# A change to a kernel

A Trainium2 kernel in raw Bass. Each change is traced through the code before it is run; then its result is given, and at the end why.

## The inputs

From the reference program:

~~~python
kernel_name = 'mk_flamingo_gated_d4_seqx_r4_a23e6f'
~~~

The reference program's inputs, by name, type and shape:

~~~text
x: float32 [8, 256, 256]
ctx_1024: float32 [8, 256, 256]
mask_BxS2_bf1: bool [8, 256]
g_xattn: float32 [4]
g_ffn: float32 [4]
L0_ffn_w_gate: float32 [704, 256]
L0_ffn_w_up: float32 [704, 256]
L0_ffn_w_down: float32 [256, 704]
L1_xattn_Wq: float32 [256, 1024]
L1_xattn_Wk: float32 [256, 1024]
L1_xattn_Wv: float32 [256, 1024]
L1_xattn_Wo: float32 [1024, 256]
L1_xattn_bo: float32 [256]
L1_ffn_gate_W: float32 [8, 256]
L1_ffn_w1_e: float32 [8, 256, 1024]
L1_ffn_w3_e: float32 [8, 256, 1024]
L1_ffn_w2_e: float32 [8, 1024, 256]
L1_ffn_w1_s: float32 [8, 256, 128]
L1_ffn_w3_s: float32 [8, 256, 128]
L1_ffn_w2_s: float32 [8, 128, 256]
L2_xattn_W_out: float32 [256, 256]
L2_xattn_b_out: float32 [256]
L2_ffn_w_gate: float32 [768, 256]
L2_ffn_w_up: float32 [768, 256]
L2_ffn_w_down: float32 [256, 768]
L3_ffn_w_gate: float32 [1024, 256]
L3_ffn_w_up: float32 [1024, 256]
L3_ffn_w_down: float32 [256, 1024]
~~~

## The kernel

This version passes the check below. Parts that the changes do not touch are left out, as marked.

~~~python
from contextlib import ExitStack
import concourse.bass as bass
from concourse import mybir
P = 128
F32 = mybir.dt.float32
F32R = mybir.dt.float32r
BF16 = mybir.dt.bfloat16
U32 = mybir.dt.uint32
I32 = mybir.dt.int32
I16 = mybir.dt.int16
U16 = mybir.dt.uint16
U8 = mybir.dt.uint8
# ... lines 13 to 15 left out
B, S, D = 8, 256, 256
TILES = B * S // P
KD = D // P
# ... lines 19 to 24 left out
        self.sem, self.per = sem, per
# ... lines 26 to 33 left out
class Core:
    def __init__(self, nc, ctx):
        self.nc, self.ctx, self.carriers = nc, ctx, 0
    def sb(self, name, shape, dt=F32):
        return self.ctx.enter_context(self.nc.sbuf_tensor(name, shape, dt))
    def sem(self, name):
        return self.ctx.enter_context(self.nc.semaphore(name))
# ... lines 41 to 51 left out
class Stage:
# ... lines 53 to 59 left out
    def sb(self, name, shape, dt=F32):
        return self.ctx.enter_context(self.nc.sbuf_tensor(f"{self.name}_{name}", shape, dt))
    def ps(self, name, shape, dt=F32):
        return self.ctx.enter_context(self.nc.psum_tensor(f"{self.name}_{name}", shape, dt))
    def sem(self, name):
        self.sems.append(self.nc.alloc_semaphore(f"{self.name}_{name}"))
        return self.sems[-1]
# ... lines 67 to 80 left out
def schedule(eng, n, steps):
    most = max(lag for lag, _ in steps)
    def turn(u, par):
        for lag, step in steps:
            if not isinstance(u, int) or 0 <= u - lag < n:
                step(u - lag, (par - lag) % 2)
    first = most + 2 + most % 2
# ... lines 88 to 100 left out
class Norm:
    def __init__(self, core, st, slots=2):
        self.core, self.nc, self.slots = core, core.nc, slots
# ... lines 104 to 118 left out
    def gpsimd_rstd(self, pool, t, par):
        nc = self.nc
        pool.wait_ge(self.var_ready, t + 1)
        nc.gpsimd.tensor_tensor(self.rstd[:, par:par + 1], self.mv[:, par, 1:2], self.core.eps[:, :],
                                ALU.add).then_inc(self.eps_added, 1)
# ... lines 124 to 135 left out
    def gpsimd_rstd_two(self, pool, t):
        nc, s = self.nc, t % self.slots
        pool.wait_ge(self.var_ready, t + 2)
        nc.gpsimd.tensor_tensor(self.rstd[:, s:s + 2], self.mv[:, s:s + 2, 1],
                                self.core.eps[:, :].broadcast_to([P, 2]), ALU.add).then_inc(self.eps_added, 2)
        pool.wait_ge(self.eps_added, t + 2)
        nc.gpsimd.tensor_tensor(self.rstd[:, s:s + 2], self.rstd[:, s:s + 2],
                                self.core.minus_half[:, :].broadcast_to([P, 2]), ALU.pow).then_inc(self.rstd_ready, 2)
# ... lines 144 to 162 left out
class Walk:
# ... lines 164 to 190 left out
    def loop(self, i, per):
        each = [len(range(k, per, self.banks.n)) for k in range(self.banks.n)]
        before = [b + c for b, c in zip(self.base, self.count)]
# ... lines 194 to 198 left out
class KeysValues:
    PER = 8
# ... lines 201 to 208 left out
        core.c_list = nc.dram_tensor("turned_context", [B, P, KD, S], F32, kind="Internal").ap()
        self.c_list = core.c_list
        st = Stage(nc, ctx, "kv")
# ... lines 212 to 221 left out
        self.last = {}
# ... lines 223 to 236 left out
        self.last[bank] = u
# ... lines 238 to 276 left out
    def all_stored(self, sp):
        sp.wait_ge(self.c_stored, 16 * B)
        for j in range(self.RING):
            sp.wait_ge(self.stored[j], 16 * ((self.ALL - self.PER) // self.RING))
KV_FAST = 11
KV_WEIGHTS = 16
def stage_fast_attention(nc, core, ins):
# ... lines 284 to 286 left out
    with ExitStack() as ctx:
        first = Norm(core, Stage(nc, ctx, "load"), 4)
        st = Stage(nc, ctx, "fa")
# ... lines 290 to 323 left out
        def _(pe):
# ... lines 325 to 333 left out
            def score(b):
                pe.wait_ge(first.done, 2 * b + 2)
# ... lines 336 to 465 left out
class Fp4:
# ... lines 467 to 469 left out
    def __init__(self, nc, st, name, width, once=False):
# ... lines 471 to 480 left out
        self.step = st.sem(f"{name}_step")
# ... lines 482 to 512 left out
    def round_up(self, dve, n):
        dve.wait_ge(self.step, n * self.STEPS + 7)
        self.nc.vector.scalar_tensor_tensor(self.up[:, :], self.above[:, :], self.HALF_MAGIC, self.a[:, :],
                                            ALU.add, ALU.add).then_inc(self.step, 1)
    def round_down(self, dve, n):
        dve.wait_ge(self.step, n * self.STEPS + 8)
        self.nc.vector.scalar_tensor_tensor(self.down[:, :], self.above[:, :], self.HALF_MAGIC, self.up[:, :],
                                            ALU.add, ALU.subtract).then_inc(self.step, 1)
# ... lines 521 to 530 left out
        st = Stage(nc, ctx, "f4n")
# ... lines 532 to 548 left out
def stage_fp4_ffn(nc, core, ins):
# ... lines 550 to 554 left out
    HALF = FF // 2
# ... lines 556 to 892 left out
def stage_cross_attention(nc, core, ins):
    HEADS, DH = 16, 64
# ... lines 895 to 900 left out
    with ExitStack() as ctx:
        st = Stage(nc, ctx, "ca")
# ... lines 903 to 1083 left out
        def _(dve):
            wm, wt = Walk(main, dve), Walk(turned, dve)
            dve.wait_ge(kv.small_in, 32)
            nc.vector.tensor_scalar(mask_add[:, :, :].rearrange("p b s -> p (b s)"), mask8[:, :], -1.0, -NEG,
                                    ALU.add, ALU.mult).then_inc(mask_ready, 1)
# ... lines 1089 to 1145 left out
        def _(pool):
            pool.wait_ge(bias_ready, 1)
            with pool.Fori(0, TILES) as t:
                nc.gpsimd.tensor_tensor(core.x[:, t, :], core.x[:, t, :], bias[:, :], ALU.add).then_inc(bias_added, 1)
# ... lines 1150 to 1152 left out
        st = Stage(nc, ctx, "nw")
# ... lines 1154 to 1160 left out
class LocalParts:
    DH, RT = 16, 4
    def __init__(self, nc, core, ins, ctx):
        self.nc, self.ins, self.core = nc, ins, core
        st = Stage(nc, ctx, "lp")
        self.const, self.loaded = core.next_weights.local_const, core.next_weights.local_in
# ... lines 1167 to 1169 left out
        self.own = st.sb("own", [P, 2])
        self.ones = st.sb("ones", [P, 2, 2, self.DH])
# ... lines 1172 to 1175 left out
    def gpsimd_constants(self, pool):
        nc, const, RT, DH, W = self.nc, self.const, self.RT, self.DH, 64
        R = P // RT
        own, ones, masks = self.own, self.ones, self.masks
        nc.gpsimd.memset(own[:, :], 1.0).then_inc(const, 1)
        nc.gpsimd.memset(ones[:, :, :, :], 0.0).then_inc(const, 1)
        nc.gpsimd.memset(masks[:, :, :, :], 0.0).then_inc(const, 1)
        pool.wait_ge(const, 3)
        for h in range(2):
            nc.gpsimd.memset(ones[:, h, h, :], 1.0).then_inc(const, 1)
        for r in range(RT):
            part = own[R * r:R * (r + 1), :]
            nc.gpsimd.affine_select(out=part, in_=part, compare_op=ALU.is_ge, fill=0.0, base=0,
                                    pattern=[[-DH, 2]], channel_multiplier=1).then_inc(const, 1)
            pool.wait_ge(const, 6 + 2 * r)
            nc.gpsimd.affine_select(out=part, in_=part, compare_op=ALU.is_ge, fill=0.0, base=DH - 1,
                                    pattern=[[DH, 2]], channel_multiplier=-1).then_inc(const, 1)
        for h in range(2):
            pool.wait_ge(const, 13 + h)
            half = masks[h * W:(h + 1) * W, :, :, :]
            nc.gpsimd.affine_select(out=half, in_=half, compare_op=ALU.is_ge, fill=NEG, base=W,
                                    pattern=[[0, 2], [0, 4], [-1, P]], channel_multiplier=1).then_inc(const, 1)
        pool.wait_ge(const, 15)
        nc.gpsimd.memset(masks[:, 0, 0:KD, 0:W], NEG).then_inc(const, 1)
        nc.gpsimd.tensor_copy(self.ident16[:, :], self.core.ident[:, :]).then_inc(const, 1)
    def wait_constants(self, eng):
        eng.wait_ge(self.const, 17)
def stage_moe(nc, core, ins):
    E = ins["L1_ffn_gate_W"].shape[0]
    F = ins["L1_ffn_w1_e"].shape[2]
    TOP = 2
# ... lines 1207 to 1214 left out
    next_w = core.next_weights
    BLOCK, WMAX = 32, 7.0
    INT_FT = next_w.int_wdT.shape[1]
# ... lines 1218 to 1223 stand in the diff
    y_list = nc.dram_tensor("moe_y_list", [ROWS, D], F32, kind="Internal").ap()
    with ExitStack() as ctx:
        st = Stage(nc, ctx, "me")
        norm = Norm(core, st)
        slot = st.sb("slot", [P, TILES, TOP], U32)
        gate = st.sb("gate", [P, TILES, TOP])
        shared_gate = st.sb("shared_gate", [P, 1])
        table = st.sb("table", [1, E + 1], I32)
        gw = st.sb("gw", [E, D])
        gwT = st.sb("gwT", [P, KD, E])
        xT = st.sb("xT", [P, KD, TILES * P])
        zeros = st.sb("zeros", [P, D])
        logits, shifted = st.sb("logits", [P, TILES, E]), st.sb("shifted", [P, TILES, E])
        top_logit = st.sb("top_logit", [P, TILES])
        ex, total, rtotal = st.sb("ex", [P, TILES, E]), st.sb("total", [P, TILES]), st.sb("rtotal", [P, TILES])
        prob = st.sb("prob", [P, TILES, E])
        best, where = st.sb("best", [P, TILES, 8]), st.sb("where", [P, TILES, 8], U32)
        expert = st.sb("expert", [P, TILES, TOP])
        iota_i, iota_e = st.sb("iota_i", [P, E], I32), st.sb("iota_e", [P, E])
        chosen = st.sb("chosen", [P, TOP, TILES, E])
        both = st.sb("both", [P, TILES, E], BF16)
        before = st.sb("before", [P, P], BF16)
        ones = st.sb("ones", [P, P], BF16)
        ranks, sums = st.sb("ranks", [P, TILES, E]), st.sb("tile_sums", [P, TILES, E])
        scan = st.sb("scan", [P, 5, TILES, E])
        tiles = st.sb("tiles", [P, 4, E])
        starts = st.sb("starts", [P, 5, E + 1])
        place = st.sb("place", [P, 3, TILES, E])
        picked, slot_f = st.sb("chosen_place", [P, TOP, TILES, E]), st.sb("slot_f", [P, TILES, TOP])
        rows = st.sb("rows", [P, BUFS, TOP, D])
# ... lines 1254 to 1263 left out
        ps_x, ps_y, ps_l, ps_r = (st.ps(n, [P, 512]) for n in ("ps_x", "ps_y", "ps_l", "ps_r"))
        gw_in, ws_in, w_in = st.sem("gw_in"), st.sem("ws_in"), [st.sem(f"w_in{j}") for j in range(2)]
        const, cleared = st.sem("const"), st.sem("cleared")
        gw_ps, gw_ready, turned, xT_ready = (st.sem(n) for n in ("gw_ps", "gw_ready", "turned", "xT_ready"))
        logits_ps, shifted_ready, exp_done = (st.sem(n) for n in ("logits_ps", "shifted_ready", "exp_done"))
        both_ready, counts_ps, slots_ready = (st.sem(n) for n in ("both_ready", "counts_ps", "slots_ready"))
        scattered, steps = st.sem("scattered"), Chain(st.sem("steps"), 200)
# ... lines 1271 to 1296 left out
        def _(sp):
# ... lines 1298 to 1307 left out
            def segment(e, e_next):
                lo, hi = bound(sp, e), bound(sp, e + 1)
                behind = nc.s_assert_within(lo + 1, 1, LAST)
                sp.wait_ge(x_ps, behind)
# ... lines 1312 to 1324 left out
            sp.wait_ge(const, 1)
            sp.dma_start(x_list.rearrange("(t p) d -> p t d", p=P),
                         zeros[:, :].unsqueeze(1).broadcast_to([P, LAST + 1, D])).then_inc(cleared, 16)
            sp.dma_start(y_list[TOP * TILES * P:ROWS, :].rearrange("(t p) d -> p t d", p=P),
                         zeros[:, :].unsqueeze(1).broadcast_to([P, E + 1, D])).then_inc(cleared, 16)
# ... lines 1330 to 1335 left out
            sp.wait_ge(scattered, 16 * TILES * TOP)
# ... lines 1337 to 1346 left out
        def _(pe):
            def nothing(at):
# ... lines 1349 to 1369 left out
            def early(t, turn=nothing):
                for c in range(2):
                    if t >= 1:
                        pe.wait_ge(h_ready[c], t)
                    gate_up(c, w13s, xT[:, :, t * P:(t + 1) * P], (gate_ps, up_ps), turn)
                if t >= 1:
                    pe.wait_ge(y_read, t)
                pe.wait_ge(h_ready[0], t + 1)
                down(0, w2s)
                turn(4)
                pe.wait_ge(h_ready[1], t + 1)
                down(1, w2s).then_inc(y_ps, 1)
                turn(5)
# ... lines 1383 to 1393 left out
            def late(i):
# ... lines 1395 to 1410 left out
            def turn_int(w, at):
                if at >= sizes[w]:
                    return
                if at == 0:
                    pe.wait_ge(int_ready, w + 1)
                g = first_part[w] + at
                if g >= 2:
                    pe.wait_ge(next_copied, g - 1)
# ... lines 1419 to 1424 stand in the diff
                    pe.wait_ge(xT_ready, n - 3)
                for kt in range(KD):
                    for m in range(2):
# ... lines 1428 to 1431 left out
            for kt in range(KD):
                last = nc.tensor.transpose(ps_l[:, kt * E:(kt + 1) * E], gw[:, kt * P:(kt + 1) * P],
                                           core.ident[0:E, 0:E])
            last.then_inc(gw_ps, 1)
            pe.wait_ge(gw_ready, 1)
            for t in range(TILES):
                pe.wait_ge(xT_ready, t // 2 + 1)
                for kt in range(KD):
                    last = nc.tensor.matmul(ps_l[:, t * E:(t + 1) * E], xT[:, kt, t * P:(t + 1) * P], gwT[:, kt, :],
                                            start=(kt == 0), stop=(kt == KD - 1))
            last.then_inc(logits_ps, 1)
            pe.wait_ge(ws_in, 16 * (2 * KD + 1))
            for t in range(EARLY):
# ... lines 1445 to 1458 stand in the diff
            with pe.Fori(0, E // 2) as i:
                segment(2 * i, 0, i * 48 + 48)
                segment(2 * i + 1, 1, i * 48 + 48)
            end = bound(pe, E)
# ... lines 1463 to 1465 left out
            for i in range(LATE):
                late(i)
        @block.scalar
        def _(act):
# ... lines 1470 to 1477 left out
            nc.scalar.activation(gwT[:, :, :].rearrange("p k e -> p (k e)"), ps_l[:, 0:KD * E], ACT.Copy
# ... lines 1479 to 1522 left out
        def _(dve):
# ... lines 1524 to 1528 left out
            def add_shared(t, filled, n, done):
                dve.wait_ge(filled, n)
                nc.vector.scalar_tensor_tensor(core.x[:, t, :], ps_y[:, 0:D], shared_gate[:, :], core.x[:, t, :],
                                               ALU.mult, ALU.add).then_inc(done, 1)
            def nothing():
                pass
            def early(t, between=nothing, behind=nothing):
                multiply(0, 2 * t + 1, silu_done, up_ps, h_ready)
                between()
                multiply(1, 2 * t + 2, silu_done, up_ps, h_ready)
                behind()
                add_shared(t, y_ps, t + 1, y_read)
# ... lines 1541 to 1547 left out
            def add_rows(t):
# ... lines 1549 to 1551 left out
                dve.wait_ge(rows_in[t % BUFS], 16 * TOP * (t // BUFS + 1))
                ch.link(nc.vector.scalar_tensor_tensor(core.x[:, t, :], rows[:, t % BUFS, 0, :], gate[:, t, 0:1],
                                                       core.x[:, t, :], ALU.mult, ALU.add))
                nc.vector.scalar_tensor_tensor(core.x[:, t, :], rows[:, t % BUFS, 1, :], gate[:, t, 1:2],
                                               core.x[:, t, :], ALU.mult, ALU.add).then_inc(x_done, 1)
# ... lines 1557 to 1580 left out
            def shift_logits():
                dve.wait_ge(const, 4)
# ... lines 1583 to 1585 left out
                link(nc.vector.tensor_copy(logits[:, :, :].rearrange("p t e -> p (t e)"), ps_l[:, 0:TILES * E]))
# ... lines 1587 to 1589 left out
            def choose_experts():
                dve.wait_ge(exp_done, 1)
                link(nc.vector.tensor_reduce(total[:, :], ex[:, :, :], AX.X, ALU.add))
# ... lines 1593 to 1600 left out
                link(nc.vector.tensor_scalar(gate[:, :, :], best[:, :, 0:TOP], core.tg[:, 5:6], 1.0 - ALPHA,
                                             ALU.mult, ALU.mult))
                link(nc.vector.tensor_copy(expert[:, :, :], where[:, :, 0:TOP]))
                for j in range(TOP):
                    link(nc.vector.tensor_tensor(chosen[:, j, :, :], wide(expert[:, :, j]),
                                                 iota_e[:, :].unsqueeze(1).broadcast_to([P, TILES, E]), ALU.is_equal))
                nc.vector.tensor_tensor(both[:, :, :], chosen[:, 0, :, :], chosen[:, 1, :, :], ALU.add
                                        ).then_inc(both_ready, 1)
            def scan_counts():
                dve.wait_ge(counts_ps, 1)
                link(nc.vector.tensor_copy(ranks[:, :, :].rearrange("p t e -> p (t e)"), ps_r[:, 0:TILES * E]))
                link(nc.vector.tensor_copy(sums[:, :, :].rearrange("p t e -> p (t e)"), ps_r[:, TILES * E:2 * TILES * E]))
                link(nc.vector.tensor_copy(scan[:, 0, :, :], sums[:, :, :]))
                for k in range(4):
                    d = 1 << k
# ... lines 1616 to 1622 stand in the diff
                link(nc.vector.tensor_scalar(tiles[:, 2, :], tiles[:, 1, :], MAGIC, 1.0, ALU.subtract, ALU.max))
                link(nc.vector.memset(starts[:, 0, 0:1], 0.0))
                link(nc.vector.tensor_copy(starts[:, 0, 1:E + 1], tiles[:, 2, :]))
                for k in range(4):
                    d = 1 << k
                    link(nc.vector.tensor_copy(starts[:, k + 1, 0:d], starts[:, k, 0:d]))
                    link(nc.vector.tensor_tensor(starts[:, k + 1, d:E + 1], starts[:, k, d:E + 1],
# ... lines 1630 to 1635 stand in the diff
                                                    float(P), place[:, 1, :, :], ALU.mult, ALU.add))
                for j in range(TOP):
                    link(nc.vector.tensor_tensor(picked[:, j, :, :], chosen[:, j, :, :], place[:, 2, :, :], ALU.mult))
# ... lines 1639 to 1651 stand in the diff
            int_max(0)
            early(4, lambda: int_scale(0), lambda: divide_and_round(0))
            int_multiply(0)
            int_max(1)
            early(5, lambda: int_scale(1), lambda: divide_and_round(1))
            int_multiply(1)
            int_max(2)
            early(6, lambda: int_scale(2), lambda: divide_and_round(2))
            int_multiply(2)
            early(7)
            early(8)
            end = bound(dve, E)
# ... lines 1664 to 1681 left out
        def _(pool):
            nc.gpsimd.memset(zeros[:, :], 0.0).then_inc(const, 1)
            nc.gpsimd.memset(ones[:, :], 1.0).then_inc(const, 1)
            nc.gpsimd.memset(before[:, :], 0.0).then_inc(const, 1)
            nc.gpsimd.iota(iota_i[:, :], pattern=[[1, E]], base=0, channel_multiplier=0).then_inc(const, 1)
            pool.wait_ge(const, 4)
            nc.gpsimd.affine_select(out=before[:, :], in_=before[:, :], compare_op=ALU.is_ge, fill=1.0,
                                    base=0, pattern=[[-1, P]], channel_multiplier=1).then_inc(const, 1)
            core.local.gpsimd_constants(pool)
# ... lines 1691 to 1696 stand in the diff
                        in_=core.xn[:, t, :], in_offset=None).then_inc(scattered, 16)
            pool.wait_ge(scattered, 16 * TILES * TOP)
            pool.wait_ge(listed_out, 1)
            for t in range(TILES):
# ... lines 1701 to 1703 left out
                for j in range(TOP):
# ... lines 1705 to 1712 left out
def stage_local_attention(nc, core, ins):
    HEADS, W = 16, 64
    DH = D // HEADS
    PAIRS = HEADS // 2
    RT = 4
# ... lines 1718 to 1723 left out
    with ExitStack() as ctx:
        st = Stage(nc, ctx, "la")
        norm = Norm(core, st)
        lp = core.local
        wo, bias, ident16, masks, own, ones = lp.wo, lp.bias, lp.ident16, lp.masks, lp.own, lp.ones
# ... lines 1729 to 1770 left out
        def nothing(*_):
# ... lines 1772 to 2002 left out
def int_gate_first(nc, core, ins, wT, wdT, scal, magic, gate, up, tern):
# ... lines 2004 to 2012 left out
    with ExitStack() as ctx:
        st = Stage(nc, ctx, "ig")
# ... lines 2015 to 2043 left out
        summed, reduced, clipped, bits = st.sem("summed"), st.sem("reduced"), st.sem("clipped"), Chain(st.sem("bits"), 8)
# ... lines 2045 to 2212 left out
        def _(dve):
# ... lines 2214 to 2251 left out
            def bit_sum(w):
                dve.wait_ge(w_in[w], 16)
                nc.vector.tensor_reduce(part[:, w:w + 1], nat[:, w, :], AX.X, ALU.add, apply_absolute_value=True
                                        ).then_inc(summed, 1)
# ... lines 2256 to 2342 left out
        def _(pool):
            nc.gpsimd.tensor_copy(ident16[:, :], core.ident[:, :]).then_inc(ident_ready, 1)
            pool.wait_ge(summed, 3)
# ... lines 2346 to 2352 left out
def stage_scan(nc, core, ins):
    TB, TG = 16, 4
    NBLK, NG = S // TB, S // TG
# ... lines 2356 to 2360 left out
    with ExitStack() as outer:
        y_all = Stage(nc, outer, "sc").sb("y_all", [P, KD, B, S])
        with ExitStack() as ctx:
            keep = Stage(nc, ctx, "sk")
            p0 = keep.sb("p0", [P, KD, B, S])
            gm = keep.sb("gm", [P, PAIRS, B, TB])
            gb, first_in = keep.sb("gb", [P, 2, TB // TG, B, TG, 2 * TG]), keep.sem("first_in")
# ... lines 2368 to 2372 left out
def load_gram(sp, gd, gm, b, n):
    TB = 16
    rows = gd[b, 0:S * S].rearrange("(k s t) -> s k t", s=TB, t=S)
    return sp.dma_start(gm[b:P:B, gram_pair(n, 0):gram_pair(n, n) + 1, b, :], rows[:, 0:n + 1, TB * n:TB * (n + 1)])
def scan_products(nc, core, ins, gd, band, p0, gm, gb, first_in, LR, TB, TG):
    NG = S // TG
    RING = B
    with ExitStack() as ctx:
        st = Stage(nc, ctx, "sp")
# ... lines 2382 to 2391 left out
        def _(sp):
# ... lines 2393 to 2400 left out
            for b in range(B):
                sp.wait_ge(g_out[b % 2], 16 * (b // 2 + 1))
                rows = gd[b, :].rearrange("(n r) -> n r", n=NG)[:, 0:TG * S].rearrange("n (i t) -> n i t", t=S)
                sp.dma_start(band[0:NG - 1, b, :, :], rows[0:NG - 1, :, 0:2 * TG]).then_inc(band_out[b % 2], 16)
                sp.dma_start(band[NG - 1, b, :, 0:TG], rows[NG - 1, :, 0:TG]).then_inc(band_out[b % 2], 16)
# ... lines 2406 to 2451 left out
        def _(act):
            def front(b):
# ... lines 2454 to 2463 left out
            front(0)
            front(1)
            for b in range(B):
                back(b)
                if b + 2 < B:
                    front(b + 2)
        @block.vector
        def _(dve):
            for b in range(B):
                dve.wait_ge(products, b + 1)
                nc.vector.tensor_scalar(p0[:, :, b:b + 1, :].rearrange("p h o t -> p (h o) t"), ps_p[:, b % 2, :, :],
                                        1.0, None, ALU.mult).then_inc(p0_ready, 1)
def scan_steps(nc, core, gd, band, p0, gm, gb, first_in, y_all, LR, TB, TG):
    NBLK, NG = S // TB, S // TG
    PER = TB // TG
# ... lines 2479 to 2485 stand in the diff
        v = st.sb("v", [P, C, S])
        nq = st.sb("nq", [P, 2, C])
        adds = st.sb("adds", [P, 2, C, 2 * TG])
        left = st.sb("left", [P, 2, C, 2 * TG])
        far = st.sb("far", [P, C, TG])
        az = st.sb("az", [P, 2, C, 1 + TG])
        ra = st.sb("ra", [P, C])
        z = st.sb("z", [P, 2, KD, TG, B])
        zT = st.sb("zT", [P, NBLK, KD, P])
        ps_z = [st.ps(f"ps_z{j}", [P, 512]) for j in range(2)]
        acc = [st.ps(f"acc{j}", [P, KD, 512]) for j in range(2)]
# ... lines 2497 to 2501 left out
        minus_mean, rstd, offset = st.sb("minus_mean", [P, B]), st.sb("rstd", [P, B]), st.sb("offset", [P, B])
        ident_scaled, f_ps, f_read = st.sem("ident_scaled"), st.sem("f_ps"), st.sem("f_read")
        mean_ready, squared, front = st.sem("mean_ready"), st.sem("squared"), Chain(st.sem("front"), 3)
# ... lines 2505 to 2511 stand in the diff
            return ap.rearrange("p (h b) -> p h b", b=B) if len(ap.shape) == 2 else ap.rearrange(
                "p (h b) t -> p h b t", b=B)
        @block.sync
        def _(sp):
            def load_band(k):
                groups = band.rearrange("n b i c -> n (b i c)")
                full = PER if k < NBLK - 1 else PER - 1
                sp.dma_start(gb[:, k % 2, 0:full, :, :, :].rearrange("p g b i c -> p (g b i c)"),
                             groups[PER * k:PER * k + full, :].rearrange("n r -> (n r)").partition_broadcast(P)
                             ).then_inc(gb_in[k % 2], 16)
                if full < PER:
                    sp.dma_start(gb[:, k % 2, full, :, :, 0:TG],
                                 band[NG - 1, :, :, 0:TG].partition_broadcast(P)).then_inc(gb_in[k % 2], 16)
# ... lines 2525 to 2527 left out
            for k in range(2, NBLK):
                for b in range(B):
                    load_gram(sp, gd, gm, b, k).then_inc(gm_in[k], 16)
                sp.wait_ge(v_ready, TB * (k - 1) + 1)
                load_band(k)
        @block.scalar
        def _(act):
            nc.scalar.activation(scaled_ident, core.ident[:, :], ACT.Copy, scale=core.tg[:, 3:4]).then_inc(ident_scaled, 1)
            nc.scalar.preload_act_table(ACT.Sigmoid)
            def front_join(j):
# ... lines 2538 to 2540 left out
            def front_square(j):
# ... lines 2542 to 2544 left out
            def front_norm(j):
                act.wait_ge(front.sem, front.per * (j + 1))
# ... lines 2547 to 2556 stand in the diff
                nc.scalar.activation(y_all[:, :, :, t], by_batch(v[:, :, t]), ACT.Sigmoid).then_inc(y_ready, 1)
                if m < SENT:
                    if i == 0 and m >= 2:
                        act.wait_ge(z_ready, m - 1)
                    nc.scalar.activation(az[:, m % 2, :, 1 + i], v[:, :, t], ACT.Sigmoid).then_inc(yz_ready, 1)
                if i == 1 and 0 < m <= SENT:
                    k, g = divmod(m - 1, PER)
                    rows = slice(32 * g, 32 * (g + 1))
# ... lines 2565 to 2572 stand in the diff
            def step(ins):
                ins.then_inc(own, 1)
                count[0] += 1
                return count[0]
            def product(out, t, c0, c1):
                m, i = divmod(t, TG)
                k, g = divmod(m, PER)
                return nc.vector.tensor_tensor(
                    by_batch(out), gb[:, k % 2, g, :, i, c0:c1].unsqueeze(1).broadcast_to([P, KD, B, c1 - c0]),
                    y_all[:, :, :, t:t + 1].broadcast_to([P, KD, B, c1 - c0]), ALU.mult)
            def decayed(out, t, src, n):
                return nc.vector.scalar_tensor_tensor(
                    out, nq[:, t % 2, :].unsqueeze(2).broadcast_to([P, C, n]), 1.0, src, ALU.add, ALU.mult)
            nq_done, summed = {}, [0]
            def square(t):
                yt = y_all[:, :, :, t]
# ... lines 2589 to 2594 stand in the diff
                reach = behind if m == NG - 1 else behind + TG
                old = behind if i == 0 else reach
                first = old if i == TG - 1 else 1
                add, lft = adds[:, t % 2, :, :], left[:, t % 2, :, :]
# ... lines 2599 to 2604 stand in the diff
                    else:
                        n = 1 + i if m < SENT else 1
                        if n > 1:
                            dve.wait_ge(yz_ready, t)
                        a_done = step(decayed(az[:, m % 2, :, 0:n], t, az[:, m % 2, :, 0:n], n))
                dve.wait_ge(own, left_done)
# ... lines 2611 to 2638 stand in the diff
                    step(product(v[:, :, TG * (m + 1):TG * (m + 2)], t, TG, 2 * TG))
                if i == TG - 1 and m < SENT:
                    dve.wait_ge(own, a_done)
                    ra_done = step(nc.vector.reciprocal(ra[:, :], az[:, m % 2, :, 0]))
                    dve.wait_ge(own, ra_done)
                    dve.wait_ge(yz_ready, t + 1)
                    if m >= 2:
                        dve.wait_ge(z_ps, m - 1)
                    nc.vector.tensor_tensor(z[:, m % 2, :, :, :].rearrange("p h i b -> p h b i"),
                                            by_batch(az[:, m % 2, :, 1:1 + TG]),
                                            by_batch(ra[:, :].unsqueeze(2)).broadcast_to([P, KD, B, TG]), ALU.mult
                                            ).then_inc(z_ready, 1)
                if old > first:
                    dve.wait_ge(own, left_done)
                    step(nc.vector.tensor_tensor(v[:, :, cols], add[:, :, first:old], lft[:, :, first:old], ALU.add))
                if t + 1 < S - 1:
                    square(t + 1)
            step(nc.vector.memset(az[:, 1, :, 0:1], 1.0))
            nc.vector.tensor_copy(by_batch(v[:, :, 0:TG]), p0[:, :, :, 0:TG]).then_inc(v_ready, 1)
            square(0)
# ... lines 2659 to 2667 left out
        def _(pe):
            def start_block(n):
                for h in range(KD):
                    nc.tensor.matmul(acc[n % 2][:, h, 0:P], core.ident[:, :], p0[:, h, :, TB * n:TB * (n + 1)],
                                     start=True, stop=True, skip_group_check=True)
            def whole(n, k):
                for h in range(KD):
                    nc.tensor.matmul(acc[n % 2][:, h, 0:P], zT[:, k, h, :],
                                     gm[:, gram_pair(n, k), :, :].rearrange("p b t -> p (b t)"),
                                     start=False, stop=True, skip_group_check=True)
            def group(n, m, c0):
                k, g = divmod(m, PER)
                rows = slice(32 * g, 32 * (g + 1))
                for h in range(KD):
                    last = nc.tensor.matmul(
                        acc[n % 2][:, h, 0:P].rearrange("p (b t) -> p b t", b=B)[:, :, c0:TB],
                        zT[rows, k, h, :], gm[rows, gram_pair(n, k), :, c0:TB],
                        start=False, stop=True, skip_group_check=True)
                return last
            def busy(passes):
                for _ in range(passes // 2):
                    nc.tensor.matmul(idle[:, 0:P], core.ident[:, :], core.ident[:, :], start=True, stop=True)
            def turn_front(j):
                if j == 0:
                    pe.wait_ge(y_ready, S // 2)
                    pe.wait_ge(ident_scaled, 1)
                else:
                    pe.wait_ge(f_read, j)
                for h in range(KD):
                    nc.tensor.matmul(ps_f[:, h * P:(h + 1) * P], y_all[:, h, j, 0:P], scaled_ident,
                                     start=True, stop=False)
                    last = nc.tensor.matmul(ps_f[:, h * P:(h + 1) * P], core.ident[:, :],
                                            core.x[:, 2 * j, h * P:(h + 1) * P], start=False, stop=True)
# ... lines 2701 to 2706 stand in the diff
                ahead = k + 2 if g >= 2 else k + 1
                share = [n for n in range(ahead - 1) if (2 if n == ahead - 2 else QUARTER[n]) == (g - 2) % PER]
                share = share if ahead < NBLK else []
                pe.wait_ge(z_ready, m + 1)
                if m >= 2:
                    pe.wait_ge(zT_ready, m - 1)
# ... lines 2713 to 2716 left out
                last.then_inc(z_ps, 1)
                early = 0
                if g == 2 and ahead < NBLK:
                    pe.wait_ge(gm_in[ahead], 16 * B)
                    start_block(ahead)
# ... lines 2722 to 2732 stand in the diff
                else:
                    group(k + 1, m, 0).then_inc(acc_ready, 1)
                if g < 2 and k + 1 < NBLK:
                    if m == 0:
                        pe.wait_ge(gm_in[1], 16 * B)
                    group(k + 1, m, 0)
# ... lines 2739 to 2745 stand in the diff
                link = front.turn(pool, j).link
                pool.wait_ge(f_read, j + 1)
                nc.gpsimd.tensor_scalar(minus_mean[:, j:j + 1], total[:, j:j + 1], -1.0 / D, None, ALU.mult
# ... lines 2749 to 2751 left out
                link(nc.gpsimd.tensor_scalar(rstd[:, j:j + 1], spread[:, j:j + 1], 1.0 / D, LN_EPS, ALU.mult, ALU.add))
                link(nc.gpsimd.tensor_tensor(rstd[:, j:j + 1], rstd[:, j:j + 1], core.minus_half[:, :], ALU.pow))
                link(nc.gpsimd.tensor_tensor(offset[:, j:j + 1], minus_mean[:, j:j + 1], rstd[:, j:j + 1], ALU.mult))
def stage_tail(nc, core, ins, y_all):
    FF = ins["L3_ffn_w_gate"].shape[0]
    FT = FF // P
    HALF = FF // 2
# ... lines 2759 to 2762 left out
    with ExitStack() as ctx:
        st = Stage(nc, ctx, "bt")
# ... lines 2765 to 2780 left out
        const, c_out_ready = st.sem("const"), st.sem("c_out_ready")
# ... lines 2782 to 2790 left out
        FIRST, LAST = 1, 8
# ... lines 2792 to 2796 left out
        def at(step, t):
# ... lines 2798 to 2876 left out
        def _(act):
            nc.scalar.preload_act_table(ACT.Silu)
            act.wait_ge(const, 5)
# ... lines 2880 to 2901 left out
            def scale_h(t):
# ... lines 2903 to 2905 left out
                for c in range(2):
                    cols = slice(c * HALF, (c + 1) * HALF)
# ... lines 2908 to 2923 left out
        def _(dve):
            nc.vector.memset(magic[:, 0:1], MAGIC).then_inc(const, 1)
            nc.vector.memset(magic[:, 1:2], -MAGIC).then_inc(const, 1)
            nc.vector.memset(tiny[:, :], 1e-5).then_inc(const, 1)
            nc.vector.memset(amax[:, :], AMAX).then_inc(const, 1)
            nc.vector.memset(amax_inv[:, :], 1.0 / AMAX).then_inc(const, 1)
# ... lines 2930 to 2955 left out
            def product(t):
                for c in range(2):
                    cols = slice(c * HALF, (c + 1) * HALF)
# ... lines 2959 to 3002 left out
        def _(pool):
            pool.wait_ge(const, 5)
# ... lines 3005 to 3029 left out
        core = Core(nc, ctx)
        core.out = out
        core.x = core.sb("x_res", [P, TILES, D])
        core.xn = core.sb("x_norm", [P, TILES, D])
        core.ident = core.sb("ident", [P, P])
        core.minus_half = core.sb("minus_half", [P, 1])
        core.eps = core.sb("eps", [P, 1])
        core.carrier = core.sb("carrier", [P, CARRIERS])
        core.tg = core.sb("tanh_g", [P, 8])
# ... lines 3039 to 3074 left out
~~~

## The check

Each version is built for the chip and then run in the instruction-level simulator with its race detector on. The run must end, and the outputs must be finite and agree with the reference within bounds. A version can fail by a data race, a semaphore race, a deadlock, NaN or inf, wrong values, a read of memory that it has not written, or a refusal by the build. The simulator fills memory that was never written with NaN and refuses most reads of bytes that still belong to an earlier tile.

## Change 1, to the kernel above

~~~diff
--- before.py
+++ after.py
@@ -1218,6 +1218,7 @@
     INT_N = INT_FT * D
     NB = INT_N // BLOCK
     BUFS = 3
+    GROUP = 3
     LAST = TOP * TILES + E
     ROWS = (LAST + 1) * P
     x_list = nc.dram_tensor("moe_x_list", [ROWS, D], F32, kind="Internal").ap()
@@ -1419,6 +1420,15 @@
                 for j, src in enumerate(int_parts(w)[at][0]):
                     last = nc.tensor.transpose(next_banks[g % 2][:, j * P:(j + 1) * P], src, core.ident[:, :])
                 last.then_inc(next_ps, 1)
+            def count_rows(at):
+                if at != 4:
+                    return
+                pe.wait_ge(both_ready, 1)
+                pe.wait_ge(const, 5)
+                flat = both[:, :, :].rearrange("p t e -> p (t e)")
+                nc.tensor.matmul(ps_r[:, 0:TILES * E], before[:, :], flat, start=True, stop=True)
+                nc.tensor.matmul(ps_r[:, TILES * E:2 * TILES * E], ones[:, :], flat, start=True, stop=True
+                                 ).then_inc(counts_ps, 1)
             banks = (ps_g[0], ps_g[1], ps_u[0], ps_u[1])
             for n in range(TILES // 2):
                 if n >= 4:
@@ -1445,14 +1455,7 @@
                 if t >= EARLY - 3:
                     early(t, lambda at: turn_int(t - (EARLY - 3), at))
                 else:
-                    early(t)
-                if t == 2:
-                    pe.wait_ge(both_ready, 1)
-                    pe.wait_ge(const, 5)
-                    flat = both[:, :, :].rearrange("p t e -> p (t e)")
-                    nc.tensor.matmul(ps_r[:, 0:TILES * E], before[:, :], flat, start=True, stop=True)
-                    nc.tensor.matmul(ps_r[:, TILES * E:2 * TILES * E], ones[:, :], flat, start=True, stop=True
-                                     ).then_inc(counts_ps, 1)
+                    early(t, count_rows if t == 0 else nothing)
             pe.wait_ge(slots_ready, 1)
             pe.wait_ge(next_copied, first_part[3])
             turn_x(0)
@@ -1616,7 +1619,7 @@
                     link(nc.vector.tensor_copy(scan[:, k + 1, 0:d, :], scan[:, k, 0:d, :]))
                     link(nc.vector.tensor_tensor(scan[:, k + 1, d:TILES, :], scan[:, k, d:TILES, :],
                                                  scan[:, k, 0:TILES - d, :], ALU.add))
-            def place_tokens():
+            def place_experts():
                 counts = scan[:, 4, TILES - 1, :]
                 link(nc.vector.tensor_scalar(tiles[:, 0, :], counts, 1.0 / P, (P - 1) / (2.0 * P), ALU.mult, ALU.add))
                 link(nc.vector.tensor_scalar(tiles[:, 1, :], tiles[:, 0, :], MAGIC, None, ALU.add))
@@ -1630,6 +1633,8 @@
                                                  starts[:, k, 0:E + 1 - d], ALU.add))
                 first = starts[:, 4, :]
                 link(nc.vector.tensor_copy(table[:, :], first[0:1, :]))
+            def place_tokens():
+                first = starts[:, 4, :]
                 link(nc.vector.tensor_tensor(place[:, 0, :, :], scan[:, 4, :, :], sums[:, :, :], ALU.subtract))
                 link(nc.vector.tensor_tensor(place[:, 1, :, :], place[:, 0, :, :], ranks[:, :, :], ALU.add))
                 link(nc.vector.scalar_tensor_tensor(place[:, 2, :, :], first[:, 0:E].unsqueeze(1).broadcast_to([P, TILES, E]),
@@ -1639,13 +1644,11 @@
                     link(nc.vector.tensor_reduce(slot_f[:, :, j], picked[:, j, :, :], AX.X, ALU.add))
                 nc.vector.tensor_copy(slot[:, :, :], slot_f[:, :, :]).then_inc(slots_ready, 1)
             shift_logits()
-            early(0)
             choose_experts()
-            early(1)
+            early(0, behind=scan_counts)
+            early(1, place_experts, place_tokens)
             early(2)
-            scan_counts()
             early(3)
-            place_tokens()
             def divide_and_round(w):
                 int_divide(w)
                 int_round(w)
@@ -1691,6 +1694,8 @@
             pool.wait_ge(cleared, 32)
             pool.wait_ge(slots_ready, 1)
             for t in range(TILES):
+                if t % GROUP == 0 and t > 0:
+                    pool.wait_ge(scattered, 16 * TOP * t)
                 for j in range(TOP):
                     nc.gpsimd.indirect_dma_start(
                         out=x_list, out_offset=bass.IndirectOffsetOnAxis(ap=slot[:, t, j:j + 1], axis=0),
@@ -2479,7 +2484,7 @@
     C = KD * B
     SENT = NG - 2
     FRONT = NG // 2 + 1
-    PASSES = 28
+    PASSES, BEGIN = 28, 20
     QUARTER = (0, 1, 0, 1, 2, 3, 0, 1, 0, 1, 2, 3, 0, 1, 2, 3)
     with ExitStack() as ctx:
         st = Stage(nc, ctx, "ss")
@@ -2505,7 +2510,7 @@
         gb_in = [st.sem(f"gb_in{j}") for j in range(2)]
         gm_in = [st.sem(f"gm_in{n}") for n in range(NBLK)]
         v_ready, y_ready, yz_ready, z_ready = (st.sem(n) for n in ("v_ready", "y_ready", "yz_ready", "z_ready"))
-        z_ps, zT_ready, acc_ready, merged = (st.sem(n) for n in ("z_ps", "zT_ready", "acc_ready", "merged"))
+        z_ps, zT_ready, acc_ready = (st.sem(n) for n in ("z_ps", "zT_ready", "acc_ready"))
         own = st.sem("own")
         block = ctx.enter_context(nc.Block())
         def by_batch(ap):
@@ -2547,10 +2552,8 @@
                 nc.scalar.activation(core.xn[:, 2 * j, :], core.x[:, 2 * j, :], ACT.Identity, scale=rstd[:, j:j + 1],
                                      bias=offset[:, j:j + 1])
             def front_slot(n):
-                for step, behind in ((front_join, 0), (front_square, 2), (front_norm, 4)):
-                    j, k = divmod(n - behind, 3)
-                    if k == 0 and 0 <= j < B:
-                        step(j)
+                if 0 <= n < 3 * B:
+                    (front_join, front_square, front_norm)[n % 3](n // 3)
             for t in range(S):
                 m, i = divmod(t, TG)
                 act.wait_ge(v_ready, t + 1)
@@ -2565,8 +2568,8 @@
                     act.wait_ge(z_ps, m)
                     nc.scalar.activation(zT[rows, k, :, :].rearrange("p h n -> p (h n)"),
                                          ps_z[(m - 1) % 2][rows, 0:KD * P], ACT.Copy).then_inc(zT_ready, 1)
-                if i in (0, TG - 1):
-                    front_slot(2 * (m - FRONT) + i // 2 - 1)
+                if i == TG - 1:
+                    front_slot(m - FRONT)
         @block.vector
         def _(dve):
             count = [0]
@@ -2589,6 +2592,33 @@
                 dve.wait_ge(y_ready, t + 1)
                 nq_done[t] = step(nc.vector.scalar_tensor_tensor(by_batch(nq[:, t % 2, :]), yt, -LR, yt,
                                                                  ALU.mult, ALU.mult))
+            def join_older(t, m, add, lft, left_done, first, old):
+                cols = slice(t + 1 + first, t + 1 + old)
+                c0 = (m + 1) % PER * TG
+                if m == 0:
+                    past = p0[:, :, :, TG:2 * TG]
+                else:
+                    past = acc[(m + 1) // PER % 2][:, :, 0:P].rearrange("p h (b t) -> p h b t", b=B)[
+                        :, :, :, c0:c0 + TG]
+                rest_done = step(decayed(lft[:, :, first:old], t, v[:, :, cols], old - first))
+                dve.wait_ge(own, left_done)
+                nc.vector.tensor_tensor(v[:, :, t + 1:t + 1 + first], add[:, :, 0:first], lft[:, :, 0:first], ALU.add
+                                        ).then_inc(v_ready, 1)
+                n = 3 if m < SENT else 1
+                if n > 1:
+                    dve.wait_ge(yz_ready, t)
+                a_done = step(decayed(az[:, m % 2, :, 0:n], t, az[:, m % 2, :, 0:n], n))
+                dve.wait_ge(own, rest_done)
+                step(nc.vector.tensor_tensor(lft[:, :, first:old], lft[:, :, first:old], add[:, :, first:old], ALU.add))
+                if m > 0:
+                    dve.wait_ge(acc_ready, m)
+                dve.wait_ge(own, a_done)
+                far_done = step(nc.vector.tensor_tensor(by_batch(far[:, :, :]), past,
+                                                        by_batch(az[:, m % 2, :, 0:1]).broadcast_to([P, KD, B, TG]),
+                                                        ALU.mult))
+                square(t + 1)
+                dve.wait_ge(own, far_done)
+                summed[0] = step(nc.vector.tensor_tensor(v[:, :, cols], lft[:, :, first:old], far[:, :, :], ALU.add))
             def token(t):
                 m, i = divmod(t, TG)
                 behind = TG - 1 - i
@@ -2599,6 +2629,9 @@
                 step(product(add[:, :, 0:old], t, i + 1, i + 1 + old))
                 dve.wait_ge(own, max(nq_done[t], summed[0]))
                 left_done = step(decayed(lft[:, :, 0:first], t, v[:, :, t + 1:t + 1 + first], first))
+                if i == 2 and m < NG - 1:
+                    join_older(t, m, add, lft, left_done, first, old)
+                    return
                 if m < NG - 1:
                     if i == 0:
                         a_done = step(decayed(az[:, m % 2, :, 0:1], t, az[:, 1 - m % 2, :, 0:1], 1))
@@ -2611,28 +2644,6 @@
                 nc.vector.tensor_tensor(v[:, :, t + 1:t + 1 + first], add[:, :, 0:first], lft[:, :, 0:first], ALU.add
                                         ).then_inc(v_ready, 1)
                 cols = slice(t + 1 + first, t + 1 + old)
-                if i == 2 and m < NG - 1:
-                    c0 = (m + 1) % PER * TG
-                    if m == 0:
-                        past = p0[:, :, :, TG:2 * TG]
-                    else:
-                        past = acc[(m + 1) // PER % 2][:, :, 0:P].rearrange("p h (b t) -> p h b t", b=B)[
-                            :, :, :, c0:c0 + TG]
-                    left_done = step(decayed(lft[:, :, first:old], t, v[:, :, cols], old - first))
-                    if m > 0:
-                        dve.wait_ge(acc_ready, m)
-                    dve.wait_ge(own, a_done)
-                    nc.vector.tensor_tensor(by_batch(far[:, :, :]), past,
-                                            by_batch(az[:, m % 2, :, 0:1]).broadcast_to([P, KD, B, TG]), ALU.mult
-                                            ).then_inc(merged, 1)
-                    dve.wait_ge(own, left_done)
-                    left_done = step(nc.vector.tensor_tensor(lft[:, :, first:old], lft[:, :, first:old],
-                                                             add[:, :, first:old], ALU.add))
-                    square(t + 1)
-                    dve.wait_ge(merged, m + 1)
-                    dve.wait_ge(own, left_done)
-                    summed[0] = step(nc.vector.tensor_tensor(v[:, :, cols], lft[:, :, first:old], far[:, :, :], ALU.add))
-                    return
                 if old > first:
                     left_done = step(decayed(lft[:, :, first:old], t, v[:, :, cols], old - first))
                 if i == 0 and m < NG - 1:
@@ -2701,6 +2712,7 @@
                 last.then_inc(f_ps, 1)
             start_block(0)
             start_block(1)
+            busy(BEGIN)
             for m in range(SENT):
                 k, g = divmod(m, PER)
                 rows = slice(32 * g, 32 * (g + 1))
@@ -2722,11 +2734,11 @@
                 elif g != 2 and share:
                     early = 1
                     whole(ahead, share[0])
-                else:
+                elif m > 0:
                     busy(4)
-                for j in range(B):
-                    if m == FRONT - 1 + (3 * j) // 2:
-                        turn_front(j)
+                j, k = divmod(m - (FRONT - 1), 3)
+                if k == 0 and 0 <= j < B:
+                    turn_front(j)
                 pe.wait_ge(zT_ready, m + 1)
                 if g < 2:
                     group(k, m, TG * (g + 2)).then_inc(acc_ready, 1)
@@ -2739,7 +2751,8 @@
                 for s in share[early:]:
                     whole(ahead, s)
                 real = 12 + 4 * len(share[early:]) + (4 if g < 2 and k + 1 < NBLK else 0)
-                busy(max(0, PASSES - real))
+                if m > 0:
+                    busy(max(0, PASSES - real))
         @block.gpsimd
         def _(pool):
             for j in range(B):
~~~

### Trace

1. Hunks in order.
 - `GROUP = 3` is a new constant.
 - `count_rows` moves two `ps_r` matmuls from after PE `early(2)` to `turn(4)` inside `early(0)`. It touches `both_ready`, `const` and `counts_ps`.
 - `place_tokens` splits into `place_experts` and `place_tokens`. DVE order becomes `choose_experts`, `early(0, behind=scan_counts)`, `early(1, place_experts, place_tokens)`.
 - Pool waits on `scattered` every third tile.
 - `BEGIN = 20` is added and the semaphore `merged` is dropped.
 - ACT `front_slot` now runs once per group, at i = 3.
 - `join_older` replaces the i == 2 branch on DVE. It touches `lft`, `az`, `far`, `v`, `own`.
 - PE gains `busy(BEGIN)`, drops the busy passes at m = 0, and finds `turn_front` through `j, k = divmod(m - (FRONT - 1), 3)`.

2. MoE counts: does PE inside `early(0)` wait on something DVE cannot yet give? PE runs both `gate_up` calls (no `h_ready` wait at t = 0), waits `h_ready[0]` ≥ 1, runs `down(0)`, then waits `both_ready` ≥ 1 and `const` ≥ 5. DVE runs `shift_logits` and `choose_experts` before any multiply, so `both_ready` depends only on the logits and on ACT's exp. ACT's order there is left out. If both silus of tile 0 come first, they need only the two `gate_up` results, which PE has already issued. DVE then does multiply 0, multiply 1, and waits `counts_ps` ≥ 1, whose matmuls precede PE's wait for `h_ready[1]`. `add_shared` waits `y_ps` ≥ 1 only after that. No cycle in the printed lines.

3. PSUM: the count matmuls fall between `down(0)` and `down(1)`, whose sum is in `ps_y`. They write `ps_r`, another bank. The Trainium skill's PSUM page limits the clearing by a starting matmul to its own bank and quadrants, so the open sum in `ps_y` survives.

4. `place_experts` writes `tiles`, `starts` and `table` from `scan[:, 4]`, produced in `early(0)`. `place_tokens` re-forms `first = starts[:, 4, :]`. `slots_ready` still comes last, after the linked `table` write. This closes.

5. Pool scatter: at t = 3 the wait is 16·2·3 = 96, from six issued DMAs of 16 each. At t = 15 it is 480, from thirty. Every wait is the full count of what was issued, so it can neither hang nor pass on a partial sum.

6. DVE `join_older`, t = 2, m = 0: behind = 1, reach = 5, old = 5, first = 1, cols = 4..7. `rest_done` fills `lft[1:5]`. Then `own` ≥ `left_done` allows the write of `v[3]` and `v_ready`. `yz_ready` ≥ 2 allows the `az[0:3]` decay, while ACT may write only columns 3 and 4. `own` ≥ `rest_done` guards the in-place `lft` sum, `own` ≥ `a_done` guards `far`, and `own` ≥ `far_done` guards the final sum, which also covers the older `lft` step. For m = 62, n = 1 and the `yz_ready` wait is skipped, as `SENT` = 62 requires. At i = 3 the wait `max(nq_done[t], summed[0])` covers the late sum, although `square(t + 1)` was counted before it.

7. `merged`: does its loss unprotect `acc`? Block k's last `far` read is at m = 4k + 2, i = 2, and DVE waits `far_done` before the i = 3 instruction that increments `z_ready`. `start_block(k + 2)` follows PE's `z_ready` ≥ 4k + 3. That closes it for `merged`.

8. ACT front: `front_slot(m - FRONT)` with FRONT = 33 gives join at m = 33, square at 34, norm at 35, repeating up to n = 23 at m = 56. PE intends `turn_front(j)` at m = 32 + 3j, one group ahead of `front_join(j)` and after the previous join. `f_read` ≥ j is then reachable. The schedule matches.

9. PE loop, names. It begins `k, g = divmod(m, PER)`. The new line in the same loop body is `j, k = divmod(m - (FRONT - 1), 3)`. It rebinds `k`, and it runs on every pass, outside any condition. Is the block number used afterwards? Yes: `group(k, m, TG * (g + 2)).then_inc(acc_ready, 1)`, `group(k + 1, m, 0).then_inc(acc_ready, 1)`, and `if g < 2 and k + 1 < NBLK: ... group(k + 1, m, 0)`. The old loop used only `j`, so block `k` survived.

10. By hand, m = 0: block 0, g = 0. −32 divided by 3 gives j = −11, k = 1. `turn_front` is skipped. After `zT_ready` ≥ 1, `group(1, 0, 8)` runs in place of `group(0, 0, 8)`. It reads `gm[0:32, gram_pair(1, 0), :, 8:16]` and adds into `acc[1]`. The printed guard for block 1, `pe.wait_ge(gm_in[1], 16 * B)`, comes only afterwards. Next, `k + 1` = 2 gives `group(2, 0, 0)`, reading `gm[0:32, gram_pair(2, 0), :, 0:16]` and adding into `acc[0]`.

11. Who orders the bytes of `gram_pair(2, 0)`? SP writes them in `load_gram(sp, gd, gm, b, k).then_inc(gm_in[k], 16)` for k = 2, eight DMAs. PE's printed wait on `gm_in[2]` is `pe.wait_ge(gm_in[ahead], 16 * B)` under `g == 2`, at m = 2. At m = 0 PE holds `z_ready`, `zT_ready` and at most `gm_in[1]`. None of these is incremented by block 2's loads. Does another path carry the order? `load_band(k)` follows those loads on SP, and DVE may later wait on `gb_in`, but SP issues `load_band(2)` only after `v_ready` ≥ 17, and the tokens behind PE's waits at m = 0 come well before that. So PE's matmul read and SP's DMA write of the same `gm` bytes are unordered.

12. m = 1: −31 gives k = 2. `group(2, 1, 12)` reads block 2's rows 32:64 before `gm_in[2]`, and `group(3, 1, 0)` reads `gram_pair(3, 0)` before `gm_in[3]`. A middle trip, m = 32 (block 8, g = 0): k = 0, so `group(0, 32, 8)` sums into `acc[0]` with a pair that is not block 8's. At m = 61 (block 15, g = 1): 29 divided by 3 gives k = 2 and `group(2, 61, 12)`. The values would be wrong throughout. Target banks also no longer follow block parity, so PE can add into the `acc` bank that DVE reads as `past` with only `acc_ready` ≥ m between them; a second unordered pair is possible.

13. Hang check: each m still gives one `acc_ready` increment through whichever branch `g` selects, so the counts hold at 62. `gram_pair` is left out; whether it refuses n below k cannot be settled. `busy(BEGIN)` issues ten matmuls of `ident` into `idle`, with no semaphore.

14. Weighing: `join_older`, the scatter groups and the moved counts close on their printed waits. The rebinding of `k` is certain on every schedule. Its first effect, at m = 0, is a matmul reading `gm` blocks whose DMAs nothing has made PE wait for. The wrong sums come from the same line but reach an output much later. The forecast is a data race on `gm`.

Verdict before the run: it fails with a data race (chance of passing: 3 in 100).

### Result

The version failed with a data race.

~~~text
RaceCondition: Single-core race (core 0)
READ(sk_gm) without proper synchronization with prior op WRITE(sk_gm) that updates ss_gm_in1 to 16, but this READ only waited on ss_gm_in1 >= 0 since its last clear or decrement (145 increments before that are not counted). The prior op is SDMA packets on HWDGE queue of SP (qSPDynamicHW) engines 0,1,2,3,4,5,6,7,8,9,10,11,12,13,14,15 (#263 on engine 0).
Prior Instruction I-14609 :  SP DMACopy out=[dt.float32@sk_gm_set+128:[[139264, 16], [128, 2], [1, 16]]] in=[dt.float32@scan_g_set+16:[[256, 16], [4096, 2], [1, 16]]] queue=qSPDynamicHW mode=Copy oob_is_err=True cce_op=AluOpType.bypass single_packet=False ant_dge_precooked=False  update:S[ss_gm_in1]+=16
Current Instruction I-19338 :  PE Matmult wait:S[ss_zT_ready]>=1 out=[dt.float32@ss_acc1_set+8:[[1024, 128], [16, 8], [1, 8]]] in=[dt.float32@sk_gm_set+136:[[17408, 32], [16, 8], [1, 8]], dt.float32@ss_zT_set:[[4096, 32], [1, 128]]] start_tensor_calc=False stop_tensor_calc=True tile_size=(32, 128) tile_position=(0, 0) 
~~~

## Trying a fix

Steps 9 and 10 found it: the read at `sk_gm_set+136` into `ss_acc1_set+8`, after `ss_zT_ready` ≥ 1, is `group(1, 0, 8)`, unordered with the load counted by `ss_gm_in1`. The remainder needs its own name, so that `k` stays the block at every later use.

~~~diff
--- before.py
+++ after.py
@@ -2737,6 +2737,6 @@
                 elif m > 0:
                     busy(4)
-                j, k = divmod(m - (FRONT - 1), 3)
-                if k == 0 and 0 <= j < B:
+                j, phase = divmod(m - (FRONT - 1), 3)
+                if phase == 0 and 0 <= j < B:
                     turn_front(j)
                 pe.wait_ge(zT_ready, m + 1)
~~~

With `k` kept, m = 0 runs `group(0, 0, 8)`, and `group(1, 0, 0)` follows the wait on `gm_in[1]`; later blocks follow their own waits and bank parity. `turn_front` keeps its schedule, m = 32 to 53, and no semaphore count changes. The remaining risk is a fault that this early stop hid: the front's left-out waits, or `join_older` without `merged`. The printed waits close both, so a pass is likely. Chance of passing: 88 in 100.

The patched version passed the check.

The run confirms that keeping `k` removes the race; the patched version was not run on a chip. The patch cures the fault, adds no wait and gives up nothing of the change. The forecast's "The printed waits close both" is false for the front: the waits in `front_join` and `front_square` stand on left-out lines, so only the pass speaks for them. No run tested the other hunks alone.

## Why change 1 failed

The rule that decides the case is from the Trainium skill's DMA page: only a DMA's full completion count shows that its data has landed. Before the change `k` stayed the block, so the `gm` reads of blocks 1 to 15 followed the printed `gm_in` wait for that same block; block 0's wait is not printed.

A chip would be harmed. The read is unordered, and even with landed data the wrong blocks are summed on every schedule (not run).

The trace in hindsight. Steps 9 and 10 decided it. Step 11 argued the race on the later `gram_pair(2, 0)` read; the checker stopped one `group` call sooner, on block 1's load. In step 12, "throughout" is too wide: at m = 2, 6 and 10 the remainder happens to be the right block. In step 2, "only" is too narrow: `both_ready` also depends on DVE's printed wait for `const` ≥ 4, which Pool's first four instructions meet without waiting.

The pass of the patched version settles, for the simulator, the doubt on the left-out ACT order in step 2. Step 12's possible conflict on `acc` springs from the same `k`, so the patched version lacks it; in the failing one the run stopped before it could show.

Step 13's doubt about `gram_pair` accepting n below k is settled by the failing version itself. PE's loop over `m` is a Python loop, so calls such as `group(0, 32, 8)` were evaluated while the kernel was built, and the simulator's message shows that the build went through.

To carry over. When a change assigns to a name inside a long loop body, by unpacking a tuple or otherwise, check that name against every later use before it is set again, above all an index that picks both the data read and the wait that guards it.
